# A change to a kernel

A Trainium2 kernel in Tile. Each change is traced through the code before it is run; then its result is given, and at the end why.

## The inputs

The reference program's inputs, by name, type and shape:

~~~text
L0_attn_x: float32 [8, 512, 512]
L0_attn_W_in: float32 [2048, 512]
L0_attn_conv_w: float32 [1024, 1, 4]
L0_attn_conv_b: float32 [1024]
L0_attn_W_x: float32 [33, 1024]
L0_attn_A_log: float32 [1024, 16]
L0_attn_dt_bias: float32 [1024]
L0_attn_out_W: float32 [512, 1024]
L0_attn_D: float32 [1024]
L0_ffn_ln1_w: float32 [512]
L0_ffn_ln2_w: float32 [512]
L0_ffn_Wq: float32 [512, 512]
L0_ffn_Wk: float32 [512, 512]
L0_ffn_Wv: float32 [512, 512]
L0_ffn_Wo: float32 [512, 512]
L0_ffn_A: float32 [512, 16]
L0_ffn_B: float32 [16, 2048]
L0_ffn_W_in_base: float32 [2048, 512]
L0_ffn_W_up_base: float32 [2048, 512]
L0_ffn_W_down: float32 [512, 2048]
~~~

## The kernel

This version passes the check below. Parts that the changes do not touch are left out, as marked.

~~~python
import math
from contextlib import ExitStack
import concourse.bass as bass
import concourse.tile as tile
from concourse import mybir
from concourse._compat import with_exitstack
from concourse.bass import ts
from concourse.masks import make_identity
F32 = mybir.dt.float32
AF = mybir.ActivationFunctionType
ALU = mybir.AluOpType
AX = mybir.AxisListType
PSUM = bass.MemoryType.PSUM
DRAM = bass.MemoryType.DRAM
P = 128
NB = 8
S = 512
DM = 512
KT = DM // P
TT = S // P
DI = 1024
ND = DI // P
NS = 16
NH = 16
HD = DM // NH
HG = NH * HD // P
NF = 2048 // P
R = 16
LN_EPS = 1e-5
RMS_EPS = 1e-6
MOD_SCALE = 0.1
MASKED = -1e30
QD = 32
@with_exitstack
def mamba_gated_ffn_kernel(
# ... lines 36 to 52 left out
    lora_a: bass.AP,
    lora_b: bass.AP,
    w_ffn: bass.AP,
    out: bass.AP,
):
    nc = tc.nc
    const = ctx.enter_context(tc.tile_pool(name="const", bufs=1))
    dram = ctx.enter_context(tc.tile_pool(name="scratch", bufs=1, space=DRAM))
    scr_x = [dram.tile([P, 2 * KT, S], F32, tag=f"scr_x{b}", name=f"scr_x{b}") for b in range(NB)]
    scr_m = [dram.tile([R, S], F32, tag=f"scr_m{b}", name=f"scr_m{b}") for b in range(NB)]
    scr_c = [dram.tile([DI, S], F32, tag=f"scr_c{b}", name=f"scr_c{b}") for b in range(NB)]
    scr_r = [dram.tile([S], F32, tag=f"scr_r{b}", name=f"scr_r{b}") for b in range(NB)]
    scr_a = dram.tile([NS, DI], F32, tag="scr_a", name="scr_a")
    ident = const.tile([P, P], F32, tag="ident", name="ident")
    make_identity(nc, ident)
    stats = const.tile([P, NB, TT, 2], F32, tag="stats", name="stats")
    wp = ctx.enter_context(tc.tile_pool(name="w", bufs=1))
    act = ctx.enter_context(tc.tile_pool(name="act", bufs=2))
    xcp = ctx.enter_context(tc.tile_pool(name="xcp", bufs=2 * ND))
    tmc = ctx.enter_context(tc.tile_pool(name="tmc", bufs=2))
    ps_1 = ctx.enter_context(tc.tile_pool(name="ps_1", bufs=2, space=PSUM))
    ctx.enter_context(tc.manual_schedule())
    banks = {"n": 0, "second": None, "special": None}
    def bank(name):
        if banks["special"]:
            return banks["special"](name)
        banks["n"] += 1
        pool = banks["second"] if banks["second"] and banks["n"] % 2 else ps_1
        return pool.tile([P, 512], F32, tag="mm", name=name)
    xnt, ht = {}, {}
    def load_xn(b):
        xnt[b] = act.tile([P, KT, S], F32, tag="xnt", name=f"xnt_{b}")
        nc.sync.dma_start(xnt[b], scr_x[b][:, :KT, :])
    def load_h(b):
        ht[b] = act.tile([P, KT, S], F32, tag="ht", name=f"ht_{b}", bufs=1)
        nc.sync.dma_start(ht[b], scr_x[b][:, KT:, :])
        modh[b] = act.tile([2 * QD, S], F32, tag="modh", name=f"modh_{b}", bufs=1)
        for i in range(2):
            nc.sync.dma_start(modh[b][i * QD : i * QD + R, :], scr_m[b])
    xc, gates, mlp, modh, spread, ys = {}, {}, {}, {}, {}, {}
    cw = wp.tile([P, ND, 4], F32, tag="cw", name="cw")
    cb = wp.tile([P, ND], F32, tag="cb", name="cb")
    dsk = wp.tile([P, ND], F32, tag="dsk", name="dsk")
    dtb = wp.tile([P, ND], F32, tag="dtb", name="dtb")
    wx = wp.tile([P, ND, 2 * NS + 1], F32, tag="wx", name="wx")
    lob = wp.tile([2 * QD, NF // 2, P], F32, tag="lob", name="lob")
    an = wp.tile([P, ND * 4, 4], F32, tag="an", name="an")
    ones = wp.tile([P, P], F32, tag="ones", name="ones")
    mb = wp.tile([P, 1], F32, tag="mb", name="mb")
    sel = wp.tile([P, 4, QD], F32, tag="sel", name="sel")
    lift = wp.tile([P, 3, P], F32, tag="lift", name="lift")
    parts_p = wp.tile([P, S], F32, tag="parts_p", name="parts_p")
    def constants():
        st = {}
        def loads():
            al = xcp.tile([P, 512], F32, tag="xc", name="al")
            st["al"] = al[:, : ND * NS].rearrange("p (d n) -> p d n", n=NS)
            nc.sync.dma_start(st["al"], a_log)
            for t, src in ((cw, conv_w), (cb, conv_b), (dsk, d_skip), (dtb, dt_bias), (wx, w_x)):
                nc.sync.dma_start(t, src)
            for i in range(2):
                nc.sync.dma_start(
                    lob[i * QD : i * QD + R],
                    lora_b.rearrange("r (f i c) -> i r f c", i=2, c=P)[i],
                )
        def decay_rates():
            for h in range(2):
                ps = bank(f"ps_al_{h}")
                for d in range(4):
                    nc.tensor.transpose(ps[:NS, ts(d, P)], st["al"][:, 4 * h + d, :], ident)
                alt = xcp.tile([P, 512], F32, tag="xc", name=f"alt_{h}")
                nc.vector.tensor_copy(alt[:NS, :], ps[:NS, :])
                nc.sync.dma_start(scr_a[:, ts(h, 512)], alt[:NS, :])
            for n in range(NS):
                nc.sync.dma_start(
                    an[n * 8 : n * 8 + 8], scr_a[n].rearrange("(g c i) -> c g i", c=8, i=4)
                )
            nc.vector.tensor_scalar(cw, cw, 0.5, None, ALU.mult)
            nc.vector.tensor_scalar(cb, cb, 0.5, None, ALU.mult)
            dts = wp.tile([P, 1], F32, tag="dts", name="dts")
            nc.vector.reduce_sum(dts, dtb, axis=AX.X)
            ps = bank("ps_dtb")
            nc.tensor.matmul(ps[:, 0:1], lhsT=ones, rhs=dts, start=True, stop=True)
            nc.vector.tensor_scalar(mb, ps[:, 0:1], 1.0 / DI, None, ALU.mult)
        def lifting():
            nc.gpsimd.memset(parts_p, 0.0)
            nc.gpsimd.memset(lift, 0.0)
            for i, (at, step) in enumerate(((0, -1), (NS, -1), (2 * NS, 0))):
                w = lift[:, i, :].rearrange("p (n c) -> p n c", n=NS)
                for half in range(2):
                    nc.gpsimd.affine_select(
                        out=w, in_=w, pattern=[[step, NS], [0, P // NS]],
                        compare_op=ALU.not_equal, fill=1.0, base=-at - 64 * half,
                        channel_multiplier=1,
                    )
        def selection():
# ... lines 149 to 151 left out
            for i in range(4):
                w = xcp.tile([P, 512], F32, tag="xc", name=f"sel_{i}")
                w = w.rearrange("p (n m) -> p n m", m=QD)
                nc.gpsimd.memset(w, 0.0)
                nc.gpsimd.affine_select(
                    out=w, in_=w, pattern=[[-QD, NS], [-1, QD]], compare_op=ALU.not_equal,
                    fill=1.0, base=i, channel_multiplier=4,
                )
                nc.vector.reduce_sum(sel[:, i, :], w.rearrange("p n m -> p m n"), axis=AX.X)
        return loads, decay_rates, selection
    def in_proj(b, c):
        w = loaded.pop(("win", b, c))
        ps = bank(f"ps_in_{b}_{c}")
        for kt in range(KT):
            nc.tensor.matmul(
                ps, lhsT=w[:, kt, :], rhs=xnt[b][:, kt, :], start=(kt == 0), stop=(kt == KT - 1)
            )
        return ps
    loaded = {}
    def load_win(b, c):
        w = wp.tile([P, KT, P], F32, tag="win", name=f"win_{b}_{c}", bufs=3)
        nc.sync.dma_start(w, w_in[c])
        loaded["win", b, c] = w
    def load_gu(b, f):
        w = wp.tile([P, 2, KT, P], F32, tag="wgu", name=f"wgu_{b}_{f}", bufs=3)
        nc.sync.dma_start(w, w_ffn[f][:, :2])
        loaded["wgu", b, f] = w
    def load_down(b, m, q):
        w = wst.tile([P, NF // 4, P], F32, tag="wd", name=f"wd_{b}_{m}_{q}", bufs=4)
        nc.sync.dma_start(w, w_ffn[ts(q, NF // 4), :, 2, m, :].rearrange("f p c -> p f c"))
        loaded["wd", b, m, q] = w
    def load_out(b, m, q):
        w = wst.tile([P, ND // 2, P], F32, tag="wout", name=f"wout_{b}_{m}_{q}", bufs=3)
        nc.sync.dma_start(w, out_w[:, ts(q, ND // 2), ts(m, P)])
        loaded["wout", b, m, q] = w
    def conv_in(b, d, when=(1, 1, 2, 4)):
        st = {}
        def taps():
            ps = st["ps"]
            acc = st["acc"]
            for k in (2, 1, 0):
                sh = 3 - k
                nc.vector.scalar_tensor_tensor(
                    acc[:, sh:], ps[:, : S - sh], cw[:, d, k : k + 1], acc[:, sh:],
                    ALU.mult, ALU.add,
                )
        def tanh():
            nc.scalar.activation(st["ps"], st["acc"], AF.Tanh)
        def silu():
            t = xcp.tile([P, S], F32, tag="xc", name=f"xc_{b}_{d}")
            nc.vector.scalar_tensor_tensor(t, st["ps"], 1.0, st["acc"], ALU.add, ALU.mult)
            xc[b, d] = t
        def store():
            nc.sync.dma_start(scr_c[b][ts(d, P), :], xc[b, d])
        def run():
            ps = in_proj(b, d)
            acc = tmc.tile([P, S], F32, tag="conv", name=f"conv_{b}_{d}")
            nc.scalar.activation(acc, ps, AF.Identity, bias=cb[:, d : d + 1], scale=cw[:, d, 3:4])
            st.update(ps=ps, acc=acc)
            return list(zip(when, (taps, tanh, silu, store)))
        return [(4, [("win", lambda: load_win(b, d))], run)]
    def z_gate(b, d):
        st = {}
        def gate():
            t = tmp.tile([P, S], F32, tag="z", name=f"z_{b}_{d}", bufs=1)
            nc.vector.scalar_tensor_tensor(t, st["th"], 1.0, st["ps"], ALU.add, ALU.mult)
            gates[b, d] = t
        def run():
            ps = in_proj(b, ND + d)
            th = tmp.tile([P, S], F32, tag="th", name=f"zth_{b}_{d}", bufs=3)
            nc.scalar.activation(th, ps, AF.Tanh, scale=0.5)
            st.update(ps=ps, th=th)
            return [(1, gate)]
        return [(4, [("win", lambda: load_win(b, ND + d))], run)]
    def gate_up(b, fp):
        st = {}
        def product(i, which):
            w = loaded["wgu", b, 2 * fp + i]
            ps = bank(f"ps_gu_{b}_{fp}_{i}_{which}")
            for kt in range(KT):
                nc.tensor.matmul(
                    ps, lhsT=w[:, which, kt, :], rhs=ht[b][:, kt, :],
                    start=(kt == 0), stop=(which == 1 and kt == KT - 1),
                )
            st[i, which] = ps
            return []
        def modulated():
            for i in range(2):
                nc.tensor.matmul(
                    st[i, 0], lhsT=lob[i * QD : i * QD + R, fp, :],
                    rhs=modh[b][i * QD : i * QD + R, :], start=False, stop=True,
                )
            for i in range(2):
                th = tmp.tile([P, S], F32, tag="th", name=f"gth_{b}_{fp}_{i}", bufs=3)
                nc.scalar.activation(th, st[i, 0], AF.Tanh, scale=0.5)
                st["th", i] = th
            return [(1, lambda: gate(0)), (1, lambda: gate(1))]
        def gate(i):
            m = mp.tile([P, S], F32, tag="m", name=f"m_{b}_{2 * fp + i}")
            nc.vector.scalar_tensor_tensor(m, st["th", i], 1.0, st[i, 0], ALU.add, ALU.mult)
            mlp[b, 2 * fp + i] = m
        def up(i):
            m = mlp[b, 2 * fp + i]
            nc.vector.scalar_tensor_tensor(m, m, 0.5, st[i, 1], ALU.mult, ALU.mult)
        def second(i):
            product(i, 1)
            loaded.pop(("wgu", b, 2 * fp + i))
            return [(2, lambda: up(i))]
        return [
            (4, [("wgu", lambda: load_gu(b, 2 * fp))], lambda: product(0, 0)),
            (4, [("wgu", lambda: load_gu(b, 2 * fp + 1))], lambda: product(1, 0)),
            (1, [], modulated),
            (4, [], lambda: second(0)),
            (4, [], lambda: second(1)),
        ]
    silus = {}
    def down_proj(b, m):
        st = {}
        def down(q):
            if q == 0:
                st["acc"] = bank(f"ps_acc_{b}_{m}")
            w = loaded.pop(("wd", b, m, q))
            for j in range(NF // 4):
                f = q * (NF // 4) + j
                nc.tensor.matmul(
                    st["acc"], lhsT=w[:, j, :], rhs=mlp[b, f], start=(f == 0), stop=(f == NF - 1)
                )
            return [(1, residual), (2, product)] if q == 3 else []
        def residual():
            f = tmp.tile([P, S], F32, tag="f", name=f"f_{b}_{m}", bufs=KT + 1)
            nc.vector.tensor_tensor(f, st["acc"], xnt[b][:, m, :], ALU.add)
            nc.scalar.activation(st["acc"], f, AF.Tanh, scale=0.5)
            st["f"] = f
        def product():
            f = st["f"]
            nc.vector.scalar_tensor_tensor(f, st["acc"], 1.0, f, ALU.add, ALU.mult)
            silus[b, m] = f
        return [
            (4, [("wd", lambda q=q: load_down(b, m, q))], lambda q=q: down(q)) for q in range(4)
        ]
    def finish(b, m):
        st = {}
        def out_proj(q):
            if q == 0:
                st["ps"] = bank(f"ps_out_{b}_{m}")
            w = loaded.pop(("wout", b, m, q))
            for d in range(4 * q, 4 * q + 4):
                nc.tensor.matmul(
                    st["ps"], lhsT=w[:, d % 4, :], rhs=xc[b, d], start=(d == 0),
                    stop=(d == ND - 1),
                )
            if q == 1:
                return [(1, product), (3, turn), (5, add), (7, store)]
            return []
        def product():
            f = st["f"] = silus.pop((b, m))
            nc.vector.scalar_tensor_tensor(f, f, 0.5, st["ps"], ALU.mult, ALU.mult)
            xt = tmp.tile([P, S], F32, tag="f", name=f"fx_{b}_{m}", bufs=KT + 1)
            xt = xt.rearrange("p (t c) -> p t c", t=TT)
            nc.sync.dma_start(xt, x[b, :, ts(m, P)].rearrange("(t p) c -> p t c", p=P))
            st["xt"] = xt
        def turn():
            ps = bank(f"ps_turn_{b}_{m}")
            for tt in range(TT):
                nc.tensor.transpose(ps[:, ts(tt, P)], st["f"][:, ts(tt, P)], ident)
            st["pt"] = ps
        def add():
            xt = st["xt"]
            nc.vector.tensor_tensor(
                xt, st["pt"].rearrange("p (t c) -> p t c", t=TT), xt, ALU.add
            )
        def store():
            nc.sync.dma_start(out[b, :, ts(m, P)].rearrange("(t p) c -> p t c", p=P), st["xt"])
        return [
            (4, [("wout", lambda: load_out(b, m, 0))], lambda: out_proj(0)),
            (5, [("wout", lambda: load_out(b, m, 1))], lambda: out_proj(1)),
        ]
    def step_size(b):
        st = {}
        W = 2 * NS + 1
        def project():
            ps = bank(f"ps_p_{b}")
            for d in range(ND):
                at = 64 * (d % 2)
                nc.tensor.matmul(
                    ps[at : at + W, :], lhsT=wx[:, d, :], rhs=xc[b, d], start=(d < 2),
                    stop=(d >= ND - 2),
                )
            def copies():
                for at in (0, 64):
                    nc.scalar.copy(parts_p[at : at + W, :], ps[at : at + W, :])
                st["parts"] = parts_p
            return [(1, copies)]
        def lifted(i, name):
            ps = bank(f"ps_{name}_{b}")
            nc.tensor.matmul(ps, lhsT=lift[:, i, :], rhs=parts_p, start=True, stop=True)
            return ps
        def turned():
            ps = bank(f"ps_v_{b}")
            for tt in range(TT):
                nc.tensor.matmul(
                    ps[:, tt : tt + 1], lhsT=st["parts"][:, ts(tt, P)], rhs=lift[:, 2, 0:1],
                    start=True, stop=True,
                )
            st["v"] = ps[:, :TT]
            return [(1, exponential), (2, logarithm), (3, softplus)]
        def exponential():
            s = tmc.tile([P, 5, TT], F32, tag="sp", name=f"sp_{b}")
            st["sp"] = v, ee, ww, ln, dd = [s[:, i, :] for i in range(5)]
            nc.vector.tensor_scalar(v, st["v"], mb, None, ALU.add)
            nc.scalar.activation(ww, v, AF.Abs)
            nc.scalar.activation(ee, ww, AF.Exp, scale=-1.0)
        def logarithm():
            v, ee, ww, ln, dd = st["sp"]
            nc.vector.tensor_scalar(ww, ee, 1.0, None, ALU.add)
            nc.scalar.activation(ln, ww, AF.Ln)
            nc.vector.tensor_scalar(dd, ww, 1.0, None, ALU.subtract)
            nc.vector.tensor_scalar(ww, dd, 0.0, None, ALU.is_equal)
            nc.vector.tensor_tensor(dd, dd, ww, ALU.add)
            nc.vector.reciprocal(dd, dd)
            nc.vector.tensor_tensor(dd, dd, ee, ALU.mult)
        def softplus():
            v, ee, ww, ln, dd = st["sp"]
            nc.vector.tensor_tensor(ln, ln, ww, ALU.add)
            nc.vector.tensor_tensor(ln, ln, dd, ALU.mult)
            nc.vector.scalar_tensor_tensor(dd, v, 0.0, ln, ALU.max, ALU.add)
            dg = tmc.tile([P, TT, P], F32, tag="conv", name=f"dg_{b}")
            nc.vector.tensor_tensor(
                dg, ident.unsqueeze(1).to_broadcast([P, TT, P]),
                dd.unsqueeze(2).to_broadcast([P, TT, P]), ALU.mult,
            )
            st["dg"] = dg
        def step():
            ps = bank(f"ps_dt_{b}")
            nc.tensor.matmul(
                ps, lhsT=ones, rhs=st["dg"].rearrange("p t c -> p (t c)"), start=True, stop=True
            )
            st["sd"] = act.tile([P, S], F32, tag="dt", name=f"dt_{b}")
            nc.scalar.copy(st["sd"], ps)
            return []
        def output():
            ps = lifted(1, "cc")
            sc = act.tile([P, S], F32, tag="cc", name=f"cc_{b}")
            nc.scalar.copy(sc, ps)
            st["sc"] = sc
            return []
        def input_():
            ps = lifted(0, "bb")
            sb = act.tile([P, S], F32, tag="bb", name=f"bb_{b}")
            def scaled():
                nc.vector.tensor_tensor(sb, ps, st["sd"], ALU.mult)
                spread[b] = (sb, st["sc"], st["sd"])
            return [(1, scaled)]
# ... lines 405 to 408 left out
    STEPS = ND * 8
    TOTAL = NB * STEPS
    xs = {}
    def place(k):
        b, r = divmod(k, STEPS)
        cbk, r = divmod(r, 8)
        ip, j = divmod(r, 4)
        return b, cbk, j, 2 * ip
    def load_scan(k):
        if k >= TOTAL:
            return
        b, cbk, j, i0 = place(k)
        t = scan.tile([P, 2, S], F32, tag="x", name=f"x_{k}")
        r = scr_c[b][cbk * P + j * QD : cbk * P + (j + 1) * QD, :]
        r = r.rearrange("(c i) t -> c (i t)", i=4)[:, i0 * S : (i0 + 2) * S]
        nc.sync.dma_start(t, r.partition_broadcast(NS))
        xs[k] = t
    def decays(k, n):
        if k >= TOTAL:
            return
        b, cbk, j, i0 = place(k)
        g = cbk * NS + j * 4 + i0 + n
        nc.scalar.activation(
            decay[n][:, 1:], spread[b][2][:, 1:], AF.Exp, scale=an[:, g // 4, g % 4 : g % 4 + 1]
        )
    def inputs(k):
# ... lines 435 to 438 left out
        if k % 2 == 0:
            if k % STEPS == 0:
                nc.scalar.copy(dtb_ps, spread[b][0])
            nc.vector.tensor_tensor(t, t, dtb_ps.unsqueeze(1).to_broadcast([P, 2, S]), ALU.mult)
        else:
            nc.gpsimd.tensor_tensor(
                t, t, spread[b][0].unsqueeze(1).to_broadcast([P, 2, S]), ALU.mult
            )
    def scan_half(k, n):
        t = xs[k][:, n, :]
        nc.vector.tensor_tensor_scan(t, decay[n], t, 0.0, ALU.mult, ALU.add)
    def outputs(k):
        b = place(k)[0]
        t = xs[k]
        nc.gpsimd.tensor_tensor(
            t, t, spread[b][1].unsqueeze(1).to_broadcast([P, 2, S]), ALU.mult
        )
    def sum_states(k):
        b, cbk, _, i0 = place(k)
        if i0 == 0:
            ys[b, cbk] = ps_y.tile([P, S], F32, tag="y", name=f"y_{b}_{cbk}")
        y = ys[b, cbk]
        for n in range(2):
            for j in range(4):
                nc.tensor.matmul(
                    y[ts(j, QD), :], lhsT=sel[:, i0 + n, :], rhs=xs[k - 3 + j][:, n, :],
                    start=(i0 + n == 0), stop=(i0 + n == 3),
                )
        for j in range(4):
            xs.pop(k - 3 + j)
        return [(1, lambda: finish_y(b, cbk))] if i0 == 2 else []
    def finish_y(b, d):
        t, y = xc[b, d], ys.pop((b, d))
        nc.vector.scalar_tensor_tensor(y, t, dsk[:, d : d + 1], y, ALU.mult, ALU.add)
        nc.vector.scalar_tensor_tensor(t, y, 0.5, gates.pop((b, d)), ALU.mult, ALU.mult)
    def batch_parts(b):
        pairs = [gate_up(b, fp) for fp in range(NF // 2)]
        convs, sizes = [], ([], [], [], [], [])
        parts = list(pairs[0])
        if 0 < b < NB - 1:
            parts.insert(1, (0, [], lambda: load_xn(b + 1)))
        if b + 1 < NB:
            convs = [conv_in(b + 1, d) for d in range(ND)]
            sizes = step_size(b + 1)
        if b > 0:
            for m in range(KT):
                parts += finish(b - 1, m)
        for i in range(1, NF // 2):
            for _ in range(2 if i == 4 else 1):
                if convs:
                    parts += convs.pop(0)
            parts += pairs[i]
        for m in range(KT):
            down = down_proj(b, m)
            if m == 1:
                parts += sizes[0] + down[:1] + sizes[1] + down[1:]
            elif m == 2:
                parts += down[:2] + sizes[2] + down[2:3] + sizes[3] + down[3:]
            elif m == 3:
                parts += sizes[4] + down
            else:
                parts += down
            if m == 0 and b + 1 < NB:
                parts.append((0, [], lambda: load_h(b + 1)))
        total = sum(p[0] for p in parts) + 4 * ND
        done, out_, z = 0, [], 0
        for p in parts:
            while z < ND and done >= total * (8 * z + 5) / STEPS:
                out_ += z_gate(b, z)
                done += 4
                z += 1
            out_.append(p)
            done += p[0]
        while z < ND:
            out_ += z_gate(b, z)
            z += 1
        return out_
    queue = []
    limits = {"win": 3, "wgu": 3, "wd": 4, "wout": 3}
    held = {}
    state = {"load": 0, "run": 0, "chunk": 0, "units": 0, "wait": False}
    later = {}
    def prefetch():
        while not state["wait"] and state["load"] < min(len(queue), state["run"] + 8):
            for kind, fn in queue[state["load"]][1]:
                if held.get(kind, 0) >= limits[kind] - 1:
                    return
                held[kind] = held.get(kind, 0) + 1
                fn()
            state["load"] += 1
    def run_part():
        prefetch()
        units, loads, fn = queue[state["run"]]
        state["run"] += 1
        for kind, _ in loads:
            held[kind] -= 1
        for delay, f in fn() or []:
            later.setdefault(state["chunk"] + delay, []).append(f)
        prefetch()
        state["units"] += units
        return units
    def next_chunk():
        state["chunk"] += 1
        for f in later.pop(state["chunk"], []):
            f()
    def flush():
        while later:
            next_chunk()
    with ExitStack() as c1:
        wa = c1.enter_context(tc.tile_pool(name="a_w", bufs=1))
        big = c1.enter_context(tc.tile_pool(name="a_big", bufs=2))
        sm = c1.enter_context(tc.tile_pool(name="a_small", bufs=6))
        pp = c1.enter_context(tc.tile_pool(name="a_p", bufs=2))
        ps_s = c1.enter_context(tc.tile_pool(name="a_ps_s", bufs=3, space=PSUM))
        ZW = NH * R + R
        xts = {}
        def load_x(b):
            xts[b] = []
            for tt in range(TT):
                xt = xcp.tile([P, DM], F32, tag="xc", name=f"xt_{b}_{tt}")
                nc.sync.dma_start(xt, x[b, ts(tt, P), :])
                xts[b].append(xt)
        load_x(0)
        ln1 = wa.tile([P, KT], F32, tag="ln1", name="ln1")
        nc.sync.dma_start(ln1, ln1_w)
        wq = wa.tile([P, HG, KT, P], F32, tag="wq", name="wq")
        nc.sync.dma_start(wq, w_q)
        wk = wa.tile([P, HG, KT, P], F32, tag="wk", name="wk")
        nc.sync.dma_start(wk, w_k)
        a_sb = wa.tile([P, KT, R], F32, tag="a_sb", name="a_sb")
        nc.sync.dma_start(a_sb, lora_a)
        wo = pp.tile([P, KT, DM], F32, tag="p3", name="wo", bufs=1)
        nc.sync.dma_start(wo, w_o)
        wv = pp.tile([P, KT, DM], F32, tag="pt0", name="wv", bufs=1)
        nc.sync.dma_start(wv, w_v)
        ln2 = wa.tile([P, KT], F32, tag="ln2", name="ln2")
        nc.sync.dma_start(ln2, ln2_w)
        nc.gpsimd.memset(ones, 1.0)
        eps_ln = wa.tile([P, 1], F32, tag="eps_ln", name="eps_ln")
        nc.vector.memset(eps_ln, LN_EPS)
        eps_rms = wa.tile([P, 1], F32, tag="eps_rms", name="eps_rms")
        nc.vector.memset(eps_rms, RMS_EPS)
        mask = wa.tile([P, P], F32, tag="mask", name="mask")
# ... lines 582 to 587 left out
        for i in range(2):
            z = wa.tile([P, TT, HG, 4, 2 * R], F32, tag=f"z{i}", name=f"z{i}")
            nc.gpsimd.memset(z, 1.0)
            zs.append(z)
        woab = wa.tile([P, HG, 4, R], F32, tag="woab", name="woab")
        nc.gpsimd.memset(woab, 0.0)
        wz = wa.tile([P, KT, ZW], F32, tag="wz", name="wz")
        scale = 1.0 / math.sqrt(HD)
        xnT, rms, norm, qks, probs, pts, outs, has, mos = {}, {}, {}, {}, {}, {}, {}, {}, {}
        def scale_weights(w, by, kt, engine):
            if engine is nc.scalar:
                engine.activation(w[:, :, kt, :], w[:, :, kt, :], AF.Copy, scale=by[:, kt : kt + 1])
            else:
                engine.tensor_scalar(
                    w[:, :, kt, :], w[:, :, kt, :], by[:, kt : kt + 1], None, ALU.mult
                )
        fold = {}
        def fold_output(hg):
            ps = bank(f"ps_woa_{hg}")
            for jt in range(KT):
                nc.tensor.matmul(
                    ps[:, :R], lhsT=wo[:, jt, ts(hg, P)], rhs=a_sb[:, jt, :],
                    start=(jt == 0), stop=(jt == KT - 1),
                )
            for h in range(4):
                nc.vector.tensor_copy(woab[ts(h, HD), hg, h, :], ps[ts(h, HD), :R])
        def turn_values(hg):
            if hg == 0:
                fold["wvt"] = act.tile([P, HG, DM], F32, tag="ht", name="wvt", bufs=1)
            ps = bank(f"ps_wvt_{hg}")
            for kt in range(KT):
                nc.tensor.transpose(ps[:, ts(kt, P)], wv[:, kt, ts(hg, P)], ident)
            nc.scalar.copy(fold["wvt"][:, hg, :], ps)
        def fold_values(i):
            if i == 0:
                t = pp.tile([P, 4, 3 * P], F32, tag="pt1", name="wzt", bufs=1)
# ... lines 624 to 648 left out
        def statistics(b, mv=None, sd=None):
            st = {"mv": mv, "sd": sd}
            def moments(tt):
                if tt == 0:
                    st["mv"] = sm.tile([P, TT, 2], F32, tag="mv", name=f"mv_{b}")
                bn = sm.tile([P, nc.vector.BN_STATS_DIM], F32, tag="bn", name=f"bn_{b}_{tt}")
                nc.vector.bn_stats(out=bn, in_=xts[b][tt])
                nc.vector.bn_aggr(out=st["mv"][:, tt, :], in_=bn)
            def deviation():
                st["sd"] = sm.tile([P, TT], F32, tag="sd", name=f"sd_{b}")
                nc.scalar.activation(st["sd"], st["mv"][:, :, 1], AF.Sqrt, bias=eps_ln)
            def variance():
                mv = st["mv"]
                rstd = stats[:, b, :, 1]
                nc.vector.reciprocal(rstd, st["sd"])
                v2 = sm.tile([P, TT], F32, tag="v2", name=f"v2_{b}")
                nc.vector.tensor_tensor(v2, mv[:, :, 1], rstd, ALU.mult)
                nc.vector.tensor_tensor(v2, v2, rstd, ALU.mult)
                st["v2"] = v2
                nc.vector.tensor_copy(stats[:, b, :, 0], mv[:, :, 0])
                norm[b] = []
            def root():
                st["sd2"] = sm.tile([P, TT], F32, tag="sd2", name=f"sd2_{b}")
                nc.scalar.activation(st["sd2"], st["v2"], AF.Sqrt, bias=eps_rms)
            def ends():
                rs2 = sm.tile([P, TT], F32, tag="rs2", name=f"rs2_{b}")
                nc.vector.reciprocal(rs2, st["sd2"])
                rows = pp.tile([P, S], F32, tag="rms", name=f"rms_{b}")
                rms[b] = (rs2, rows)
                if b == 0:
                    dg = pp.tile([P, S], F32, tag="o_sb", name="dg")
# ... lines 680 to 692 left out
        def first_input():
            st = {}
            mv = sm.tile([P, TT, 2], F32, tag="mv", name="mv_0")
            sd = sm.tile([P, TT], F32, tag="sd", name="sd_0")
            norm[0] = []
            def moments(tt):
                bn = sm.tile([P, nc.vector.BN_STATS_DIM], F32, tag="bn", name=f"bn_0_{tt}")
                nc.vector.bn_stats(out=bn, in_=xts[0][tt])
                nc.vector.bn_aggr(out=mv[:, tt, :], in_=bn)
                nc.scalar.activation(
                    sd[:, tt : tt + 1], mv[:, tt, 1:2], AF.Sqrt, bias=eps_ln
                )
            def turned(tt, deviated):
                if not deviated:
                    nc.vector.reciprocal(stats[:, 0, tt, 1:2], sd[:, tt : tt + 1])
                    nc.vector.tensor_copy(stats[:, 0, tt, 0:1], mv[:, tt, 0:1])
                normalise(0, tt)
                ps = bank(f"ps_x_0_{tt}")
                for kt in range(KT):
                    nc.tensor.transpose(ps[:, ts(kt, P)], norm[0][tt][:, ts(kt, P)], ident)
                nc.scalar.copy(
                    xnT[0][:, :, ts(tt, P)], ps.rearrange("p (k c) -> p k c", k=KT)
                )
            ln1s = wa.tile([P, KT], F32, tag="ln1s", name="ln1s")
# ... lines 717 to 737 left out
        def normalise(b, tt):
            if tt == 0:
                xnT[b] = act.tile([P, KT, S], F32, tag="xnt", name=f"xnT_{b}")
            n = xcp.tile([P, DM], F32, tag="xc", name=f"xn_{b}_{tt}")
            nc.vector.tensor_scalar(
                n, xts[b][tt], stats[:, b, tt, 0:1], stats[:, b, tt, 1:2],
                ALU.subtract, ALU.mult,
            )
            norm[b].append(n)
        def turn(b, kt):
            ps = bank(f"ps_x_{b}_{kt}")
            for tt in range(TT):
                nc.tensor.transpose(ps[:, ts(tt, P)], norm[b][tt][:, ts(kt, P)], ident)
            if kt % 2 == 0:
                nc.vector.tensor_copy(xnT[b][:, kt, :], ps)
            else:
                nc.scalar.copy(xnT[b][:, kt, :], ps)
            if kt == KT - 1:
                nc.sync.dma_start(scr_x[b][:, :KT, :], xnT[b])
        def weigh(b):
            hT = act.tile([P, KT, S], F32, tag="ht", name=f"hT_{b}", bufs=1)
            for kt in range(KT):
                nc.gpsimd.tensor_tensor(hT[:, kt, :], xnT[b][:, kt, :], rms[b][1], ALU.mult)
                nc.gpsimd.tensor_scalar(
                    hT[:, kt, :], hT[:, kt, :], ln2[:, kt : kt + 1], None, ALU.mult
                )
            nc.gpsimd.dma_start(scr_x[b][:, KT:, :], hT)
        def values(b, tt):
# ... lines 766 to 777 left out
            if tt == 0:
                has[b] = sm.tile([P, TT, R], F32, tag="ha", name=f"ha_{b}", bufs=2)
            nc.vector.tensor_scalar(has[b][:, tt, :], ps[:, NH * R : ZW], rs2, None, ALU.mult)
        def query_key(b, hg, nm):
            ps = bank(f"ps_{nm}_{b}_{hg}")
            w = wq if nm == "q" else wk
            for kt in range(KT):
                nc.tensor.matmul(
                    ps, lhsT=w[:, hg, kt, :], rhs=xnT[b][:, kt, :],
                    start=(kt == 0), stop=(kt == KT - 1),
                )
            t = pp.tile([P, S], F32, tag=nm, name=f"{nm}_{b}_{hg}")
            nc.vector.tensor_tensor(t, ps, rms[b][1], ALU.mult)
            qks[b, hg, nm] = t
        def scores(b, hg, qt):
# ... lines 793 to 795 left out
            sc = [ps_s.tile([P, 2, 512], F32, tag="s", name=f"s_{at}_{i}") for i in range(2)]
# ... lines 797 to 801 left out
            mx = [sm.tile([P, 2], F32, tag="mx", name=f"mx_{at}_{i}") for i in range(2)]
# ... lines 803 to 808 left out
            pr = pp.tile([P, 4, w], F32, tag=f"p{qt}", name=f"p_{b}_{hg}_{qt}", bufs=1)
            probs[b, hg, qt] = pr
            def exps(i):
                for n in range(2):
                    nc.scalar.activation(
                        pr[:, 2 * i + n, :], sc[i][:, n, :w], AF.Exp, bias=mx[i][:, n : n + 1]
                    )
            return exps
        def turn_probs(b, hg, kt, qt, engine):
            if qt == kt:
                pts[b, hg, kt] = pp.tile(
# ... lines 820 to 832 left out
        def attend(b, hg):
            ps = bank(f"o_ps_{b}_{hg}")
            for kt in range(TT):
                pt = pts.pop((b, hg, kt))
                for h in range(4):
                    nc.tensor.matmul(
                        ps[ts(h, HD), kt * P :], lhsT=zs[b % 2][:, kt, hg, h, :],
                        rhs=pt[:, h, :], start=(kt == 0), stop=(kt == TT - 1),
                    )
            o_sb = pp.tile([P, S], F32, tag="o_sb", name=f"o_{b}_{hg}")
            nc.scalar.copy(o_sb, ps)
            outs[b, hg] = o_sb
        def divide(b, hg):
# ... lines 846 to 850 left out
            den = sm.tile([P, TT, 4], F32, tag="den", name=f"den_{b}_{hg}")
            nc.vector.reciprocal(den, v[:, :, :, R])
            if hg == 0:
                mos[b] = pp.tile([P, TT, R, NH], F32, tag="mo", name=f"mo_{b}", bufs=1)
# ... lines 855 to 859 left out
        def modulation(b):
            at = sm.tile([P, TT, R], F32, tag="at", name=f"at_{b}", bufs=2)
# ... lines 862 to 864 left out
            def turned():
                ps = bank(f"ps_mod_{b}")
                for tt in range(TT):
                    nc.tensor.transpose(ps[:R, ts(tt, P)], at[:, tt, :], ident)
                mt = tmc.tile([P, S], F32, tag="conv", name=f"mod_t_{b}")[:R, :]
                nc.vector.tensor_copy(mt, ps[:R, :])
                nc.gpsimd.dma_start(scr_m[b], mt)
            return turned
        ORDER = (
# ... lines 874 to 878 left out
        ORDER = tuple(o.split() for o in ORDER)
        FOLLOW = ((3, 4), (4, 4), (2, 2), (3, 4))
        later_a = {}
        clock = [0]
        def piece(fn, *args):
            clock[0] += 1
            for f in later_a.pop(clock[0], []):
                f()
            return fn(*args) if fn else None
        def after(delay, f):
            later_a.setdefault(clock[0] + delay, []).append(f)
# ... lines 890 to 902 left out
        sizes = step_size(0)
        def in_special(get, part):
            def run():
                banks["special"] = get
                r = part[2]()
                banks["special"] = None
                return r
            for delay, f in piece(run) or []:
                after(delay, f)
        def convolution(d):
            pair = ps_s.tile([P, 2, 512], F32, tag="s", name=f"s_conv_{d}")
            when = (2, 7, 9, 11) if d % 2 else (3, 7, 9, 11)
            in_special(lambda name: pair[:, 0, :], conv_in(0, d, when)[0])
            if d + 3 < ND:
                load_win(0, d + 3)
            elif d == ND - 3:
                load_h(0)
            elif d == ND - 1:
                load_xn(1)
                queue.extend(batch_parts(0))
                prefetch()
        def steps_of_time(i):
            pair = ps_s.tile([P, 2, 512], F32, tag="s", name=f"s_steps_{i}")
            in_special(lambda name: pair[:, 0, :], sizes[i][0])
        items = [(b, hg) for b in range(NB) for hg in range(HG)]
        for g in range(len(items)):
# ... lines 929 to 961 left out
            for s in range(TT):
                for w in ORDER[s]:
# ... lines 964 to 986 left out
                    elif todo[w]:
                        f = todo[w].pop(0)
                        if w in ("x", "z"):
                            piece(f)
# ... lines 991 to 995 left out
                if (b, hg, s) in const_steps:
                    const_steps[b, hg, s]()
            assert not any(todo.values())
        last = items[-1]
        spare = {}
        def in_spare(fn, *args):
            i = spare["n"] = spare.get("n", -1) + 1
            pair = ps_s.tile([P, 2, 512], F32, tag="s", name=f"s_spare_{i}")
            def run():
                banks["special"] = lambda name: pair[:, 0, :]
                r = fn(*args)
                banks["special"] = None
                return r
            return piece(run)
        def turns_of_last(*which):
            for w in which:
                piece(turn_probs, *last, int(w[0]), int(w[1]), w[2])
        piece(attend, *items[-2])
        turns_of_last("00a", "01d", "11a")
# ... lines 1015 to 1023 left out
        turns_of_last("23a", "33d")
        state["wait"] = True
        piece(run_part)
        in_spare(attend, *last)
        steps_of_time(4)
        in_spare(divide, *last)
        mod = modulation(NB - 1)
        piece(run_part)
        in_spare(mod)
        while later_a:
            piece(None)
    wst = ctx.enter_context(tc.tile_pool(name="wst", bufs=2))
    mp = ctx.enter_context(tc.tile_pool(name="mp", bufs=NF))
    scan = ctx.enter_context(tc.tile_pool(name="scan", bufs=10))
    tmp = ctx.enter_context(tc.tile_pool(name="tmp", bufs=2))
    banks["second"] = ctx.enter_context(tc.tile_pool(name="ps_2", bufs=2, space=PSUM))
    ps_y = ctx.enter_context(tc.tile_pool(name="ps_y", bufs=1, space=PSUM))
    ps_a = ctx.enter_context(tc.tile_pool(name="ps_a", bufs=1, space=PSUM))
    decay = [ps_a.tile([P, S], F32, tag=f"decay{n}", name=f"decay_{n}") for n in range(2)]
    for n in range(2):
        nc.vector.memset(decay[n][:, 0:1], 0.0)
    dtb_ps = ps_a.tile([P, S], F32, tag="dtb_ps", name="dtb_ps")
    for k in range(4):
        load_scan(k)
    state["wait"] = False
    run_part()
    flush()
# ... lines 1051 to 1053 left out
    bursts = {}
    for b in range(NB):
        n0 = len(queue) if b else 0
        if b:
            queue.extend(batch_parts(b))
        total = sum(p[0] for p in queue[n0:])
        ahead = 0 if b else state["units"]
        done = 0
        total -= ahead
        for s in range(STEPS):
            k = b * STEPS + s
            for c in range(2):
                next_chunk()
                if c == 1 and k in bursts:
                    for delay, f in sum_states(bursts.pop(k)):
                        later.setdefault(state["chunk"] + delay, []).append(f)
                while state["run"] < len(queue) and done < total * (2 * s + c + 1) / (2 * STEPS):
                    done += run_part()
                decays(k + c, 1 - c)
                scan_half(k, c)
# ... lines 1074 to 1078 left out
            inputs(k + 2)
    while bursts:
        k = min(bursts)
        for _ in range(2):
            if state["run"] < len(queue):
                run_part()
            next_chunk()
        for delay, f in sum_states(bursts.pop(k)):
            later.setdefault(state["chunk"] + delay, []).append(f)
        next_chunk()
    for m in range(KT):
        queue.extend(finish(NB - 1, m))
    while state["run"] < len(queue):
        run_part()
        next_chunk()
    flush()
def _laid_out(inputs):
    import numpy as np
    a = {k: np.asarray(v) for k, v in inputs.items()}
    def chunks(w):
        return w.reshape(-1, P, w.shape[1] // P, P).transpose(0, 3, 2, 1)
    def inner(w):
        w = w.reshape(w.shape[0] // P, P, *w.shape[1:])
        return w.transpose(1, 0, *range(2, w.ndim))
    down = a["L0_ffn_W_down"].T.reshape(NF, P, 1, KT, P)
    gate = chunks(a["L0_ffn_W_in_base"])[:, :, None]
    up = chunks(a["L0_ffn_W_up_base"])[:, :, None]
    laid = {
# ... lines 1107 to 1121 left out
        "lora_a": inner(a["L0_ffn_A"]),
        "lora_b": a["L0_ffn_B"],
        "w_ffn": np.concatenate([gate, up, down], axis=2),
    }
    return {k: np.ascontiguousarray(v) for k, v in laid.items()}
def kernel(**inputs):
    import concourse.bacc as bacc
    from concourse.bass_utils import run_bass_kernel_spmd
    nc = bacc.Bacc("TRN2", target_bir_lowering=False, num_devices=1)
    arrays, args = {}, []
    for name, a in _laid_out(inputs).items():
        arrays[f"in_{name}"] = a
        args.append(
            nc.dram_tensor(f"in_{name}", a.shape, mybir.dt.from_np(a.dtype), kind="ExternalInput").ap()
        )
    out = nc.dram_tensor("out_0", (NB, S, DM), F32, kind="ExternalOutput").ap()
# ... lines 1138 to 1142 left out
~~~

## The check

Each version is built for the chip and then run in the instruction-level simulator with its race detector on. The run must end, and the outputs must be finite and agree with the reference within bounds. A version can fail by a data race, a semaphore race, a deadlock, NaN or inf, wrong values, a read of memory that it has not written, or a refusal by the build. The simulator fills memory that was never written with NaN and refuses most reads of bytes that still belong to an earlier tile. Tile gives a tile its slot at its first write; tiles of one tag take their slots in the order in which the code first writes them, while other ready work may be reordered; a deadlock over slots is found when the kernel is built.

## Change 1, to the kernel above

~~~diff
--- before.py
+++ after.py
@@ -77,7 +77,7 @@
         if banks["special"]:
             return banks["special"](name)
         banks["n"] += 1
-        pool = banks["second"] if banks["second"] and banks["n"] % 2 else ps_1
+        pool = banks["second"] if banks["second"] and banks["n"] % 4 // 2 else ps_1
         return pool.tile([P, 512], F32, tag="mm", name=name)
     xnt, ht = {}, {}
     def load_xn(b):
@@ -86,8 +86,8 @@
     def load_h(b):
         ht[b] = act.tile([P, KT, S], F32, tag="ht", name=f"ht_{b}", bufs=1)
         nc.sync.dma_start(ht[b], scr_x[b][:, KT:, :])
-        modh[b] = act.tile([2 * QD, S], F32, tag="modh", name=f"modh_{b}", bufs=1)
-        for i in range(2):
+        modh[b] = act.tile([4 * QD, S], F32, tag="modh", name=f"modh_{b}", bufs=1)
+        for i in range(4):
             nc.sync.dma_start(modh[b][i * QD : i * QD + R, :], scr_m[b])
     xc, gates, mlp, modh, spread, ys = {}, {}, {}, {}, {}, {}
     cw = wp.tile([P, ND, 4], F32, tag="cw", name="cw")
@@ -95,7 +95,7 @@
     dsk = wp.tile([P, ND], F32, tag="dsk", name="dsk")
     dtb = wp.tile([P, ND], F32, tag="dtb", name="dtb")
     wx = wp.tile([P, ND, 2 * NS + 1], F32, tag="wx", name="wx")
-    lob = wp.tile([2 * QD, NF // 2, P], F32, tag="lob", name="lob")
+    lob = wp.tile([4 * QD, NF // 4, P], F32, tag="lob", name="lob")
     an = wp.tile([P, ND * 4, 4], F32, tag="an", name="an")
     ones = wp.tile([P, P], F32, tag="ones", name="ones")
     mb = wp.tile([P, 1], F32, tag="mb", name="mb")
@@ -110,10 +110,10 @@
             nc.sync.dma_start(st["al"], a_log)
             for t, src in ((cw, conv_w), (cb, conv_b), (dsk, d_skip), (dtb, dt_bias), (wx, w_x)):
                 nc.sync.dma_start(t, src)
-            for i in range(2):
+            for i in range(4):
                 nc.sync.dma_start(
                     lob[i * QD : i * QD + R],
-                    lora_b.rearrange("r (f i c) -> i r f c", i=2, c=P)[i],
+                    lora_b.rearrange("r (f i c) -> i r f c", i=4, c=P)[i],
                 )
         def decay_rates():
             for h in range(2):
@@ -172,10 +172,10 @@
         w = wp.tile([P, KT, P], F32, tag="win", name=f"win_{b}_{c}", bufs=3)
         nc.sync.dma_start(w, w_in[c])
         loaded["win", b, c] = w
-    def load_gu(b, f):
-        w = wp.tile([P, 2, KT, P], F32, tag="wgu", name=f"wgu_{b}_{f}", bufs=3)
-        nc.sync.dma_start(w, w_ffn[f][:, :2])
-        loaded["wgu", b, f] = w
+    def load_gu(b, f, which):
+        w = wp.tile([P, KT, P], F32, tag="wgu", name=f"wgu_{b}_{f}_{which}", bufs=6)
+        nc.sync.dma_start(w, w_ffn[f][:, which])
+        loaded["wgu", b, f, which] = w
     def load_down(b, m, q):
         w = wst.tile([P, NF // 4, P], F32, tag="wd", name=f"wd_{b}_{m}_{q}", bufs=4)
         nc.sync.dma_start(w, w_ffn[ts(q, NF // 4), :, 2, m, :].rearrange("f p c -> p f c"))
@@ -223,47 +223,54 @@
             st.update(ps=ps, th=th)
             return [(1, gate)]
         return [(4, [("win", lambda: load_win(b, ND + d))], run)]
-    def gate_up(b, fp):
+    def gate_up(b, fq):
         st = {}
-        def product(i, which):
-            w = loaded["wgu", b, 2 * fp + i]
-            ps = bank(f"ps_gu_{b}_{fp}_{i}_{which}")
-            for kt in range(KT):
+        def product(i, which, kts):
+            if kts[0] == 0:
+                st[i, which] = bank(f"ps_gu_{b}_{fq}_{i}_{which}")
+            w = loaded["wgu", b, 4 * fq + i, which]
+            for kt in kts:
                 nc.tensor.matmul(
-                    ps, lhsT=w[:, which, kt, :], rhs=ht[b][:, kt, :],
-                    start=(kt == 0), stop=(which == 1 and kt == KT - 1),
-                )
-            st[i, which] = ps
+                    st[i, which], lhsT=w[:, kt, :], rhs=ht[b][:, kt, :], start=(kt == 0),
+                    stop=(kt == KT - 1 and (which == 1 or i == 3)),
+                )
+            if kts[-1] == KT - 1:
+                loaded.pop(("wgu", b, 4 * fq + i, which))
             return []
-        def modulated():
-            for i in range(2):
+        def last():
+            product(3, 0, range(1))
+            for i in range(4):
                 nc.tensor.matmul(
-                    st[i, 0], lhsT=lob[i * QD : i * QD + R, fp, :],
-                    rhs=modh[b][i * QD : i * QD + R, :], start=False, stop=True,
-                )
-            for i in range(2):
-                th = tmp.tile([P, S], F32, tag="th", name=f"gth_{b}_{fp}_{i}", bufs=3)
-                nc.scalar.activation(th, st[i, 0], AF.Tanh, scale=0.5)
-                st["th", i] = th
-            return [(1, lambda: gate(0)), (1, lambda: gate(1))]
+                    st[i, 0], lhsT=lob[i * QD : i * QD + R, fq, :],
+                    rhs=modh[b][i * QD : i * QD + R, :], start=False, stop=(i < 3),
+                )
+            product(3, 0, range(1, KT))
+            tanh(0)
+            tanh(1)
+            return [
+                (1, lambda: gate(0)), (1, lambda: tanh(2)), (2, lambda: gate(1)),
+                (2, lambda: tanh(3)), (3, lambda: gate(2)), (4, lambda: gate(3)),
+            ]
+        def tanh(i):
+            th = tmp.tile([P, S], F32, tag="th", name=f"gth_{b}_{fq}_{i}", bufs=3)
+            nc.scalar.activation(th, st[i, 0], AF.Tanh, scale=0.5)
+            st["th", i] = th
         def gate(i):
-            m = mp.tile([P, S], F32, tag="m", name=f"m_{b}_{2 * fp + i}")
+            m = mp.tile([P, S], F32, tag="m", name=f"m_{b}_{4 * fq + i}")
             nc.vector.scalar_tensor_tensor(m, st["th", i], 1.0, st[i, 0], ALU.add, ALU.mult)
-            mlp[b, 2 * fp + i] = m
+            mlp[b, 4 * fq + i] = m
         def up(i):
-            m = mlp[b, 2 * fp + i]
+            m = mlp[b, 4 * fq + i]
             nc.vector.scalar_tensor_tensor(m, m, 0.5, st[i, 1], ALU.mult, ALU.mult)
         def second(i):
-            product(i, 1)
-            loaded.pop(("wgu", b, 2 * fp + i))
+            product(i, 1, range(KT))
             return [(2, lambda: up(i))]
-        return [
-            (4, [("wgu", lambda: load_gu(b, 2 * fp))], lambda: product(0, 0)),
-            (4, [("wgu", lambda: load_gu(b, 2 * fp + 1))], lambda: product(1, 0)),
-            (1, [], modulated),
-            (4, [], lambda: second(0)),
-            (4, [], lambda: second(1)),
-        ]
+        def part(i, which, units, fn):
+            p = units, [("wgu", lambda: load_gu(b, 4 * fq + i, which))], fn
+            return p + ("glued",) if which == 0 and i > 0 else p
+        gates = [part(i, 0, 4, lambda i=i: product(i, 0, range(KT))) for i in range(3)]
+        gates.append(part(3, 0, 5, last))
+        return gates, [part(i, 1, 4, lambda i=i: second(i)) for i in range(4)]
     silus = {}
     def down_proj(b, m):
         st = {}
@@ -301,7 +308,7 @@
                     stop=(d == ND - 1),
                 )
             if q == 1:
-                return [(1, product), (3, turn), (5, add), (7, store)]
+                return [(1, product)]
             return []
         def product():
             f = st["f"] = silus.pop((b, m))
@@ -315,6 +322,7 @@
             for tt in range(TT):
                 nc.tensor.transpose(ps[:, ts(tt, P)], st["f"][:, ts(tt, P)], ident)
             st["pt"] = ps
+            return [(2, add), (4, store)]
         def add():
             xt = st["xt"]
             nc.vector.tensor_tensor(
@@ -324,8 +332,8 @@
             nc.sync.dma_start(out[b, :, ts(m, P)].rearrange("(t p) c -> p t c", p=P), st["xt"])
         return [
             (4, [("wout", lambda: load_out(b, m, 0))], lambda: out_proj(0)),
-            (5, [("wout", lambda: load_out(b, m, 1))], lambda: out_proj(1)),
-        ]
+            (4, [("wout", lambda: load_out(b, m, 1))], lambda: out_proj(1)),
+        ], (1, [], turn)
     def step_size(b):
         st = {}
         W = 2 * NS + 1
@@ -472,22 +480,26 @@
         nc.vector.scalar_tensor_tensor(y, t, dsk[:, d : d + 1], y, ALU.mult, ALU.add)
         nc.vector.scalar_tensor_tensor(t, y, 0.5, gates.pop((b, d)), ALU.mult, ALU.mult)
     def batch_parts(b):
-        pairs = [gate_up(b, fp) for fp in range(NF // 2)]
-        convs, sizes = [], ([], [], [], [], [])
-        parts = list(pairs[0])
+        quads = [gate_up(b, fq) for fq in range(NF // 4)]
+        sizes = ([], [], [], [], [])
+        parts = quads[0][0] + quads[0][1]
         if 0 < b < NB - 1:
             parts.insert(1, (0, [], lambda: load_xn(b + 1)))
+        convs = [[]] * ND
         if b + 1 < NB:
             convs = [conv_in(b + 1, d) for d in range(ND)]
             sizes = step_size(b + 1)
         if b > 0:
-            for m in range(KT):
-                parts += finish(b - 1, m)
-        for i in range(1, NF // 2):
-            for _ in range(2 if i == 4 else 1):
-                if convs:
-                    parts += convs.pop(0)
-            parts += pairs[i]
+            done = [finish(b - 1, m) for m in range(KT)]
+            parts += done[0][0] + done[1][0] + [done[0][1]] + done[2][0] + [done[1][1]]
+            parts += convs[0] + done[3][0] + [done[2][1]] + convs[1]
+            turns = [done[3][1]]
+        else:
+            parts += convs[0] + convs[1]
+            turns = []
+        parts += quads[1][0] + turns + convs[2] + quads[1][1] + convs[3] + convs[4]
+        parts += quads[2][0] + convs[5] + quads[2][1] + convs[6]
+        parts += quads[3][0] + convs[7] + quads[3][1]
         for m in range(KT):
             down = down_proj(b, m)
             if m == 1:
@@ -503,7 +515,7 @@
         total = sum(p[0] for p in parts) + 4 * ND
         done, out_, z = 0, [], 0
         for p in parts:
-            while z < ND and done >= total * (8 * z + 5) / STEPS:
+            while z < ND and done >= total * (8 * z + 5) / STEPS and not p[3:]:
                 out_ += z_gate(b, z)
                 done += 4
                 z += 1
@@ -514,7 +526,7 @@
             z += 1
         return out_
     queue = []
-    limits = {"win": 3, "wgu": 3, "wd": 4, "wout": 3}
+    limits = {"win": 3, "wgu": 6, "wd": 4, "wout": 3}
     held = {}
     state = {"load": 0, "run": 0, "chunk": 0, "units": 0, "wait": False}
     later = {}
@@ -528,7 +540,7 @@
             state["load"] += 1
     def run_part():
         prefetch()
-        units, loads, fn = queue[state["run"]]
+        units, loads, fn = queue[state["run"]][:3]
         state["run"] += 1
         for kind, _ in loads:
             held[kind] -= 1
@@ -1037,6 +1049,7 @@
     scan = ctx.enter_context(tc.tile_pool(name="scan", bufs=10))
     tmp = ctx.enter_context(tc.tile_pool(name="tmp", bufs=2))
     banks["second"] = ctx.enter_context(tc.tile_pool(name="ps_2", bufs=2, space=PSUM))
+    banks["n"] = 1
     ps_y = ctx.enter_context(tc.tile_pool(name="ps_y", bufs=1, space=PSUM))
     ps_a = ctx.enter_context(tc.tile_pool(name="ps_a", bufs=1, space=PSUM))
     decay = [ps_a.tile([P, S], F32, tag=f"decay{n}", name=f"decay_{n}") for n in range(2)]
@@ -1086,8 +1099,9 @@
         for delay, f in sum_states(bursts.pop(k)):
             later.setdefault(state["chunk"] + delay, []).append(f)
         next_chunk()
-    for m in range(KT):
-        queue.extend(finish(NB - 1, m))
+    done = [finish(NB - 1, m) for m in range(KT)]
+    queue.extend(done[0][0] + done[1][0] + [done[0][1]] + done[2][0] + [done[1][1]])
+    queue.extend(done[3][0] + [done[2][1], done[3][1]])
     while state["run"] < len(queue):
         run_part()
         next_chunk()
~~~

### Trace

1. Hunks in order.
- `bank`: the pool choice becomes `n % 4 // 2`; tag "mm", pools ps_1 and ps_2.
- `modh`, `lob`: 128 partitions with four 16-row copies at 0/32/64/96; `lob` has NF//4 columns; four loads each.
- `load_gu`: one half per tile, tag "wgu", bufs 6, keyed by `which`.
- `gate_up`: quads; four gate banks open at once; the LoRA matmuls sit inside `last`; tanh and gate are deferred by 0 to 4 chunks; "glued" marks.
- `finish`: `turn` becomes a 1-unit queue part that returns add and store.
- `batch_parts`: new order, and the z test skips glued parts.
- `limits["wgu"]` = 6, `[:3]` unpacking, `banks["n"] = 1`, new tail order.

2. Indices. `"r (f i c) -> i r f c", i=4` puts FFN column block 4f+i at `lob[i*QD:i*QD+R, f]`. The reader uses `lob[..., fq, :]` for block `4 * fq + i`. With NF=16, f runs 0..3, and w_ffn is indexed by the same 4fq+i. `modh` rows i*32..i*32+15 come from `scr_m[b]`, and exactly those rows are read. Rows 16..31 of each group stay unwritten and unread, so no NaN enters.

3. Is an operand at partition 96 legal? The Trainium skill's TensorE page allows row tiles at 0/32/64/96 when both operands start there. Both start at i*QD with K=16. The four outputs are four different tiles, hence four banks.

4. Does bank 3 see two row tiles at once? `product(3,0,range(1))` is a full-row matmul, then the row-96 tile, then full-row matmuls again. The skill warns of different row tiles in one bank. A full-height matmul uses row group 96 as well, so it shares array rows with its neighbour and follows it in order. Rows 0, 32 and 64 write other banks. That closes the question.

5. Accumulation. st[3,0] has `start` at kt=0, LoRA with start=False and stop=False, then kt=1..3 with stop at kt=3. For i<3 the stop is on LoRA. Each group owns its bank, so no other start clears its bits.

6. Bank rotation. Two run_parts inside the first stage take the two ps_1 slots for st[0,0] and st[1,0]; a third there would have reached `modulated` in the old code, before `tmp` exists. After `banks["n"] = 1`, the next n are 2 and 3 (ps_2) for st[2,0] and st[3,0], then 4 and 5 (ps_1). The rotation over the two pools is four deep. PSUM totals 2+2+1+3 = 8 banks.

7. Can a fifth bank be requested while a quad is open? `turn` no longer fires as a deferred call, and z gates are barred before glued parts. `load_xn`, inserted at index 1, is not glued, but there done=4 is far below 5/64 of about 300. The other deferred calls allocate no "mm" bank.

8. After `last` in chunk c, the next request needs st[0,0] free. A middle batch is 132 gate units, 36 finish, 32 conv, 64 down, 32 z and a few for step_size, partly left out: about 304 over 128 chunks, or 2.4 per chunk. `last` costs 5, so the next part comes at c+2 or later; gate(0) ran at c+1. The following one needs gate(1), c+2. In a middle batch z2 comes at c+2, and the 1-unit turn3 plus conv2 in chunk c+4 still follow gate(1). The third request comes at c+4 or later (gate(2) is at c+3), and the fourth at c+5 or later (gate(3) is at c+4).

9. "th", 3 slots: tanh0 and tanh1 at c; gate0 is listed before tanh2 at c+1; tanh3 at c+2 reuses th0's slot, already read. A z gate at c+2 takes th1's slot after gate(1), which ran at the start of that chunk. It holds.

10. "wgu": six tiles of 4·128·4 = 2048 bytes equal the old three of 4096. `held` stops at 5, and each tile is fully read in its own part, so load k follows the reads of load k-6. `lob` shrinks by 2 KiB and `modh` keeps its bytes per partition. During `wait`, the first five loads are already present and two are consumed.

11. z delay. Before quad 2, done is about 134 and the threshold for z3 is about 138, so z3 waits for `last`, at about 151 units, near chunk 64. gate(3) then lands near chunk 65. Scan 31 occupies chunks 63 and 64, and sum_states for it cannot come before chunk 66, with finish_y one chunk later. `gates.pop` finds its key, though the burst lines are left out.

12. "f", 5 slots. Four silu tiles f0..f3 and fx0 fill it. fx1 is first written in `product` of m=1, at the chunk after `out_proj(1)` of m=1. `turn` of m=0 is the next part, and since 4 units exceed one chunk's share, it is coded after that write. So is fx1 waiting on a read coded later? Yes: f0's last reader is turn0. The tail repeats this, with one part per chunk.

13. Does that close a cycle? The waiter is a DMA on the sync queue. turn0 is TensorE work; it needs f0 (VectorE, emitted earlier), `ident`, and a bank whose readers were emitted earlier. No TensorE work is coded between the two. VectorE's product(1) does not touch fx1, and `add` comes later. No engine that turn0 depends on waits for fx1. With engines independent, f0 is released and the DMA proceeds. Only a scheduler that freezes one global order would stop here, and the printed lines do not settle what `manual_schedule` freezes. fx2 on f1 and fx3 on f2 follow the same pattern.

14. "xc", 16 slots. conv0 of batch b+1 is now coded before `done[3][0]`, which still reads xc[b-1,0]. The silu write is at +2. By the count, conv0 runs near chunk 29 and the q=0 part near chunk 30, ahead of the write at 31. If it slipped, VectorE would wait for TensorE work that needs only earlier VectorE results. No cycle appears.

15. ht and modh have one buffer; `load_h(b+1)` stays after the first down projection, past every quad. In step 12's path `add` and `store` follow turn by 2 and 4, so data order is kept.

16. Weighing. Values, indices, space and banks close. The riskiest access is fx1's DMA into the five-slot "f" tag before turn0 is coded; it is closed by turn0's independence of the sync queue, with a slot deadlock at build as the remaining danger. The forecast is a pass, with D as the main alternative.

Verdict before the run: it passes the check (chance of passing: 60 in 100).

### Result

The version passed the check. It also gave the right result on a Trainium2 chip.

## Why change 1 passed

A near version deadlocked:

~~~text
DeadlockException: Deadlock detected!
Tile ps_gu_0_0_2_0_7229 (needed by I-7230, InstMatmult from kernel.py::233) is waiting for a slot of tag 'mm' of pool 'ps_1' (bufs=2); all of that tag's slots are held by ps_gu_0_0_0_0_7130, ps_gu_0_0_1_0_7173.
Tile wgu_0_4_0_7298 (needed by I-7299, InstDMACopy from kernel.py::177) is waiting for a slot of tag 'wgu' of pool 'w' (bufs=6); all of that tag's slots are held by wgu_0_0_1_6878, wgu_0_1_1_7225, wgu_0_2_0_6874, wgu_0_2_1_7227, wgu_0_3_0_6876, wgu_0_3_1_7234.
If the tiles on a line above must be live at the same time, raise bufs= for their tag or give some of them another tag.
  line 1151, in kernel: with tile.TileContext(nc) as tc:
~~~

From that version to this one:

~~~diff
--- before.py
+++ after.py
@@ -78,5 +78,5 @@
             return banks["special"](name)
         banks["n"] += 1
-        pool = banks["second"] if banks["second"] and banks["n"] % 2 else ps_1
+        pool = banks["second"] if banks["second"] and banks["n"] % 4 // 2 else ps_1
         return pool.tile([P, 512], F32, tag="mm", name=name)
     xnt, ht = {}, {}
@@ -1050,4 +1050,5 @@
     tmp = ctx.enter_context(tc.tile_pool(name="tmp", bufs=2))
     banks["second"] = ctx.enter_context(tc.tile_pool(name="ps_2", bufs=2, space=PSUM))
+    banks["n"] = 1
     ps_y = ctx.enter_context(tc.tile_pool(name="ps_y", bufs=1, space=PSUM))
     ps_a = ctx.enter_context(tc.tile_pool(name="ps_a", bufs=1, space=PSUM))
~~~

The easiest place to break is the first quad of batch 0. Its first two gate banks, `ps_gu_0_0_0_0` and `ps_gu_0_0_1_0`, are taken while `banks["second"]` is still `None`, so both come from `ps_1`, which has two slots. Neither can be freed before `last`, which holds their LoRA matmuls and first tanh calls and which comes after `product(2, 0, ...)` in the code.

The near version alternates with `banks["n"] % 2`. Its message shows the third tile, `ps_gu_0_0_2_0`, sent to `ps_1` while exactly those two tiles hold it. The `wgu` line is likely a consequence: the quad's remaining weights are never consumed.

Here `banks["n"] = 1` makes the next counts 2 and 3. `banks["n"] % 4 // 2` gives 1 for both, so the third and fourth banks come from `ps_2`. Counts 4 and 5 then return to `ps_1`. Alternation would put one of these two banks in `ps_1` whatever the starting count, so resetting the count alone would not help (not run). The new expression without the reset would depend on the count left by the first stage (not run).

The rule comes from the code and the message: tiles live together must fit the slots of their pool and tag.

The trace in hindsight. The forecast was right. Step 6 decided it: two tiles in `ps_1`, then counts 2 and 3 in `ps_2`, then 4 and 5 in `ps_1`. Recounted, one detail is false: step 13 says that `fx3` waits on `f2`. By the time `product` of m=3 is coded, `turn` of m=0, `turn` of m=1 and `store` of m=0 are already coded, so the slots of `f0`, `f1` and `fx0` serve `fx1`, `fx2` and `fx3`, and `fx3` need not wait for the later `turn` of m=2. The forecast does not depend on it. Step 16 ranked the `fx1` slot as the riskiest place, while the near version's run points to the bank choice of step 6.

The pass settles the build doubt left open in step 13: `fx1` may wait for a slot whose last reader, `turn` of m=0, is coded later. The right result on the chip supports steps 3 and 4 on the row tile at 96 inside a full-height accumulation; step 4 itself rested on inference. Step 11 rested on the left-out burst lines.

To carry over. When a change holds more PSUM tiles open at once across a point where a second pool appears, count which pool each open tile takes from the first one on. Check that no pool is asked for more tiles of one tag than that tag's `bufs` before the first release.
